# A change to a kernel

A Trainium2 kernel in raw Bass for eight cores. Each change is traced through the code before it is run; then its result is given, and at the end why.

## The inputs

From the reference program:

~~~python
kernel_name = 'mk_prb_d1_jaxref_1024_67583b'
def setup_inputs(seed: int = 0):
    np.random.seed(seed)
    _w = jnp.asarray
    def _L0_attn_setup():
        import jax, jax.numpy as jnp
        import numpy as np
        B, S, D = (4, 4096, 1024)
        key = jax.random.key(seed)
        ks = jax.random.split(key, 7)
        scale = 1.0 / np.sqrt(D)
        return {'x': jax.random.normal(ks[0], (B, S, D), dtype=jnp.float32), 'Wk': jax.random.normal(ks[1], (D, D), dtype=jnp.float32) * scale, 'bk': jax.random.normal(ks[2], (D,), dtype=jnp.float32) * scale, 'Wv': jax.random.normal(ks[3], (D, D), dtype=jnp.float32) * scale, 'bv': jax.random.normal(ks[4], (D,), dtype=jnp.float32) * scale, 'Wq': jax.random.normal(ks[5], (D, D), dtype=jnp.float32) * scale, 'bq': jax.random.normal(ks[6], (D,), dtype=jnp.float32) * scale}
    _L0_attn_in = _L0_attn_setup()
    def _L0_ffn_setup():
        import jax, jax.numpy as jnp
        import numpy as np
        import math
        D_IN = 1024
        FEATURES = (4096, 4096, 1024)
        BATCH, SEQ = (8, 2048)
        def _conn_dense(kernel_bool, x):
            w = jnp.where(kernel_bool, jnp.float32(1.0), jnp.float32(-1.0))
            return x @ w
        key = jax.random.key(seed)
        kx, kk0, kk1, kk2 = jax.random.split(key, 4)
        x = jax.random.normal(kx, (BATCH, SEQ, D_IN), dtype=jnp.float32)
        k0 = jax.random.randint(kk0, (2 * D_IN, FEATURES[0]), 0, 2).astype(jnp.bool_)
        k1 = jax.random.randint(kk1, (FEATURES[0], FEATURES[1]), 0, 2).astype(jnp.bool_)
        k2 = jax.random.randint(kk2, (FEATURES[1], FEATURES[2]), 0, 2).astype(jnp.bool_)
        s0 = jnp.asarray(1.0 / math.sqrt(2 * D_IN), dtype=jnp.float32)
        s1 = jnp.asarray(1.0 / math.sqrt(FEATURES[0]), dtype=jnp.float32)
        s2 = jnp.asarray(1.0 / math.sqrt(FEATURES[1]), dtype=jnp.float32)
        return {'x': x, 'k0': k0, 'k1': k1, 'k2': k2, 's0': s0, 's1': s1, 's2': s2}
    _L0_ffn_in = _L0_ffn_setup()
    _d = {
        "L0_attn_x": _L0_attn_in["x"],
        "L0_attn_Wk": _L0_attn_in["Wk"],
        "L0_attn_bk": _L0_attn_in["bk"],
        "L0_attn_Wv": _L0_attn_in["Wv"],
        "L0_attn_bv": _L0_attn_in["bv"],
        "L0_attn_Wq": _L0_attn_in["Wq"],
        "L0_attn_bq": _L0_attn_in["bq"],
        "L0_ffn_k0": _L0_ffn_in["k0"],
        "L0_ffn_k1": _L0_ffn_in["k1"],
        "L0_ffn_k2": _L0_ffn_in["k2"],
        "L0_ffn_s0": _L0_ffn_in["s0"],
        "L0_ffn_s1": _L0_ffn_in["s1"],
        "L0_ffn_s2": _L0_ffn_in["s2"],
    }
    _x0 = _d["L0_attn_x"]
    _d["L0_attn_x"] = jax.random.normal(jax.random.fold_in(jax.random.key(seed), 1), (4, 8192, 1024), dtype=_x0.dtype)
    del _x0
    return _d
~~~

## The kernel

This version passes the check below. Parts that the changes do not touch are left out, as marked.

~~~python
import math
import numpy as np
import ml_dtypes
from contextlib import ExitStack
import concourse.bass as bass
import concourse.mybir as mybir
from concourse.bass_utils import run_bass_kernel_spmd
from concourse.alu_op_type import AluOpType as OP
F32 = mybir.dt.float32
BF16 = mybir.dt.bfloat16
U8 = mybir.dt.uint8
U16 = mybir.dt.uint16
# ... lines 13 to 18 left out
NMB = 4
NDK = 8
TST = 512
NTC = 4
NST = 8
TC = NST * TST
# ... lines 25 to 53 left out
def cols(mb, ri):
    at = mb // 2 * 512 + ri * 256 + mb % 2 * 128
# ... lines 56 to 89 left out
for _t in range(NT):
    _stage("first", _t)
    if _t:
        _stage("last", _t - 1)
    _stage("double" if _t else "single", _t)
# ... lines 95 to 103 left out
    return kind in ("first", "single") or (kind == "double" and p == "P1")
def corners(r):
    n = sum(2 for x in range(r) if corner_by_act(x))
    return n, 2 * r - n
FINAL = {"P2": (0, 0), "P4": (1, 0), "P5": (1, 1), "P3": (0, 1)}
INNER = ((0, 0), (1, 1), (1, 0), (0, 1))
BLOCK0, BLOCKS = {}, []
for _r, (_k, _t, _x, _p) in enumerate(ROUNDS):
    BLOCK0[_r] = len(BLOCKS)
    if _k == "single":
        BLOCKS += [(_r, c) for c in INNER]
    elif _k == "double" and _p in FINAL:
        BLOCKS += [(_r, c) for c in INNER]
def blocks_before(t):
    return sum(1 for r, _ in BLOCKS if ROUNDS[r][1] < t)
RING = 4
CHUNK0, CHUNK_END = [], []
for _r, (_k, _t, _x, _p) in enumerate(ROUNDS):
    CHUNK0.append(len(CHUNK_END))
    CHUNK_END += [step_of(_r, p, 1) + 1 for p in (("P4", "P3") if _k == "first" else ORDER)]
def chunk_of(r, prod):
    if ROUNDS[r][0] == "first":
        return CHUNK0[r] + (PROD_AT[prod] >= 3)
    return CHUNK0[r] + ORDER.index(prod)
PROD_AT = {"P1": 0, "P2": 1, "P4": 2, "P7": 3, "P5": 4, "P3": 5, "P6": 6}
SUM_AT = {"P5": 0, "P6": 1, "P7": 2, "P3": 3}
DIRECT = {"P1": (0, 0), "P2": (0, 1), "P4": (1, 1)}
UNITS = ([(0, mh, m) for mh in range(4) for m in range(2)]
         + [(1, mi, kq) for mi in range(8) for kq in range(4)]
         + [(2, kh, k) for kh in range(2) for k in range(4)])
HALF0 = [2 * u if u < 8 else u + 8 for u in range(len(UNITS) + 1)]
# ... lines 135 to 144 stand in the diff
LATE = ((), (0,), (1,), (2, 3))
SECOND = [(g, p, q) for g in range(2) for p in OUTER for q in range(2)]
SECOND_SPOTS, _u = {}, 0
for _r in range(9, 16):
    for _i, _n in ((0, 0 if _r == 9 else 3 if _r < 12 else 2), (1, 1), (3, 1)):
        SECOND_SPOTS[(_r, _i)] = range(_u, min(_u + _n, len(SECOND)))
        _u = min(_u + _n, len(SECOND))
assert _u == len(SECOND)
def host_consts():
    e = np.arange(512)[:, None].astype(np.float64)
    trig = np.zeros((2, 512, 512))
    G = np.zeros((NMB, 2, 128, 512))
    c = 1.0 / (D * np.sqrt(D))
    for eo in range(2):
        m = 2.0 * np.arange(256)[None, :] + eo
        trig[eo, :, :256] = np.cos(2 * np.pi * e * m / D)
        trig[eo, :, 256:] = -np.sin(2 * np.pi * e * m / D)
        g = np.stack([2 * c * np.cos(2 * np.pi * e * m / D).T, -2 * c * np.sin(2 * np.pi * e * m / D).T])
        if eo == 0:
            trig[0, :, 256] = (-1.0) ** np.arange(512)
            g[0, 0] = c
            g[1, 0] = c * (-1.0) ** np.arange(512)
        for h in range(2):
            G[2 * eo + h] = g[:, h * 128:(h + 1) * 128]
    return (np.ascontiguousarray(trig.reshape(2 * 512, 512).astype(np.float32).astype(BF)),
            np.ascontiguousarray(G.reshape(D, 512).astype(np.float32).astype(BF)))
def build_nc():
    nc = bass.Bass("TRN2", target_bir_lowering=False)
    x_own = nc.dram_tensor("x_own", [TC, D], F32, kind="ExternalInput")
    x_extra = nc.dram_tensor("x_extra", [TC, D], F32, kind="ExternalInput")
    Wmat = nc.dram_tensor("Wmat", [N_FOLD, 128, NDK * 256], F32, kind="ExternalInput")
# ... lines 176 to 185 left out
    xnt_dram = nc.dram_tensor("xnt_dram", [NST, 128, NDK * TST], F16, kind="Internal")
# ... lines 187 to 243 left out
    s_dve = sem("s_dve")
# ... lines 245 to 279 left out
    carry = sb("carry", [128, 2 * NMB], F32)
# ... lines 281 to 287 left out
          for i in range(4)]
    singles = [pd[2][:, 0:512], pd[2][:, 512:1024], pd[3][:, 0:512], pd[3][:, 512:1024]]
    banks = [[pd[i][:, q * 512:(q + 1) * 512] for q in range(2)] for i in range(3)]
    block = es.enter_context(nc.Block())
    def layout(part, *specs):
        made, pos = {}, 0
        with ExitStack() as stack:
            for at, name, shape, dt, size in specs:
                if at * 1024 > pos:
                    stack.enter_context(nc.sbuf_tensor(f"gap_{part}_{at}", [128, at * 1024 - pos], U8))
                made[name] = stack.enter_context(nc.sbuf_tensor(name, shape, dt))
                pos = (at + size) * 1024
        return made
    la = layout("a",
                *[(4 * i, f"xring{i}", [128, D], F32, 4) for i in range(6)],
                *[(24 + 4 * i, f"wsd{i}", [128, 8 * 256], BF16, 4) for i in range(2)],
                *[(8 + 4 * i, f"xring{i}", [128, D], F32, 4) for i in range(6, 10)],
                (48, "trig", [128, 8 * 512], BF16, 8),
                (56, "xn_x", [128, 32 * D], F16, 64),
                *[(120 + 16 * i, "A" + p, [128, NDK * D], BF16, 16) for i, p in enumerate("kvq")],
                (168, "xn_f0", [128, NDK * TST], F16, 8),
                *[(176 + 8 * i, f"wtmp{i}", [128, 8 * 256], F32, 8) for i in range(2)])
    lb = layout("b",
                (32, "gram", [128, NDK * D], F16, 16),
                *[(48 + 4 * i, f"prod{i}", [128, 2 * D], BF16, 4) for i in range(2)],
                (80, "brow_k", [1, D], BF16, 2), (82, "brow_v", [1, D], BF16, 2),
                (84, "srow", [1, D], F16, 2), (86, "t16", [1, 512], BF16, 1),
                (192, "xn_t0", [128, NTC * D], F16, 8),
                (200, "xsum", [128, D], F32, 4), (204, "xsum_h", [128, D], F16, 2))
    lc = layout("c",
                (24, "z0", [128, NMB * D], BF16, 8),
# ... lines 319 to 325 stand in the diff
                (88, "squares", [128, D], BF16, 2),
                (92, "sG", [128, 8 * 512], BF16, 8),
                (100, "xn_t", [128, NTC * D], F16, 8),
                *[(108 + 4 * i, f"w8s{i}", [128, 4 * 1024], F8, 4) for i in range(2)],
                (116, "tern", [128, 4 * 1024], U8, 4),
                (176, "xn_f1", [128, NDK * TST], F16, 8),
                *[(184 + 4 * i, f"raw{i}", [128, 4 * 1024], U8, 4) for i in range(2)],
                *[(192 + 4 * i, f"sums{i}", [128, 4 * 1024], U8, 4) for i in range(2)],
                *[(200 + 3 * i, f"w8q{i}", [128, 3 * 1024], F8, 3) for i in range(2)])
    lw = layout("w", *[(8 * i, f"wtmp{i + 2}", [128, 8 * 256], F32, 8) for i in range(3)])
    SLOT0 = dict(zip(ORDER, (120, 128, 136, 144, 152, 160, 56)))
    SLOT1 = dict(zip(ORDER, (64, 24, 32, 40, 48, 72, 80)))
    ld = layout("d",
                *sorted([(at, f"r0{p}_{k}", [128, 8 * 512], F16, 8)
                         for k, slots in enumerate((SLOT0, SLOT1)) for p, at in slots.items()]
                        + [(at, f"ring{i}", [128, 4096], F8, 4) for i, at in enumerate((104, 116, 168, 172))]
                        + [(176 + 4 * i + 2 * q, f"snap{i}_{q}", [128, 512], F32, 2)
                           for i in range(2) for q in range(2)]))
    le = layout("e",
                *[(8 * i, f"xr{i}", [128, 8 * 512], F16, 8) for i in range(2)],
                (16, "xcP6", [128, 4 * 512], F16, 4), (20, "xcP7", [128, 4 * 512], F16, 4),
                *[(90 + q, f"b12_{q}", [128, 512], F16, 1) for q in range(2)],
                (100, "xcP4", [128, 4 * 512], F16, 4))
    lf = layout("f",
                *[(16 + 2 * i, f"w_{i}", [128, 512], F32, 2) for i in range(4)],
                *[(88 + 2 * i, f"stage{i}", [128, 1024], F16, 2) for i in range(2)],
                *[(92 + 2 * i, f"v_{6 + i}", [128, 512], F32, 2) for i in range(2)],
                *[(96 + 2 * i, f"w_{4 + i}", [128, 512], F32, 2) for i in range(4)],
                *[(108 + 2 * i, f"v_{i}", [128, 512], F32, 2) for i in range(4)],
                *[(184 + 4 * i, f"jit{p}", [128, 8 * 256], F16, 4) for i, p in enumerate(("P5", "P6", "P7", "P4"))],
                *[(200 + 2 * i, f"v_{4 + i}", [128, 512], F32, 2) for i in range(2)],
                (204, "stage2", [128, 1024], F16, 2))
    lg = layout("g",
                (0, "op1", [128, 5 * 2048], F16, 20), (20, "xa4", [128, D], F32, 4),
                *[(24 + 4 * i, f"xa{12 + i}", [128, D], F32, 4) for i in range(2)],
                *[(64 + 4 * i, f"xa{8 + i}", [128, D], F32, 4) for i in range(2)],
                (88, "part0", [128, D], BF16, 2),
                *[(92 + 4 * i, f"xa{i}", [128, D], F32, 4) for i in range(2)],
                (100, "xa5", [128, D], F32, 4),
                *[(108 + 4 * i, f"xa{2 + i}", [128, D], F32, 4) for i in range(2)],
                *[(120 + 4 * i, f"xa{x}", [128, D], F32, 4) for i, x in enumerate((6, 7, 10, 11))],
                (184, "op0", [128, 5 * 2048], F16, 20), (204, "part1", [128, D], BF16, 2))
    lh = layout("h",
                (92, "stage2_0", [128, 1024], F16, 2),
                (96, "da1", [128, 2 * 2048], F8, 4),
                *[(108 + 4 * i, f"d{'ab'[i]}0", [128, 2 * 2048], F8, 4) for i in range(2)],
                *[(184 + 8 * i, f"din{i}", [128, 2 * 4096], F8, 8) for i in range(2)],
                (200, "db1", [128, 2 * 2048], F8, 4))
    xring = [la[f"xring{i}"] for i in range(10)]
    wsd, wtmp, trig, xn_x = [la["wsd0"], la["wsd1"]], [la["wtmp0"], la["wtmp1"]], la["trig"], la["xn_x"]
    wtmp += [lw["wtmp2"], lw["wtmp3"], lw["wtmp4"]]
    sA = {p: la["A" + p] for p in "kvq"}
    xn_f = [la["xn_f0"], lc["xn_f1"]]
    raw_t = [lc["raw0"], lc["raw1"]]
    gram, prod = lb["gram"], [lb["prod0"], lb["prod1"]]
    brow, srow, t16 = {"k": lb["brow_k"], "v": lb["brow_v"]}, lb["srow"], lb["t16"]
    z_t = [lc["z0"], lc["z1"]]
# ... lines 383 to 389 stand in the diff
    r0 = {p: [ld[f"r0{p}_{k}"] for k in range(2)] for p in ORDER}
    xr = [le["xr0"], le["xr1"]]
    xop = {"P1": xr[0][:, 0:2048], "P2": xr[0][:, 2048:4096], "P5": xr[1][:, 0:2048], "P3": xr[1][:, 2048:4096]}
    xop |= {p: le["xc" + p][:] for p in ("P6", "P7", "P4")}
    v_acc = {c: [lf[f"v_{2 * i + q}"] for q in range(2)] for i, c in enumerate(INNER)}
    w_acc = {c: [lf[f"w_{2 * i + q}"] for q in range(2)] for i, c in enumerate(INNER)}
    jit = {p: lf["jit" + p] for p in ("P5", "P6", "P7", "P4")}
    op_t = [lg["op0"], lg["op1"]]
    OP_AT = {"P1": 0, "P7": 0, "P5": 1, "P2": 2, "P4": 2, "P3": 3, "P6": 4}
    xa, part_b = [lg[f"xa{i}"] for i in range(14)], [lg["part0"], lg["part1"]]
    din, d_a, d_b = ([lh[f"{n}{i}"] for i in range(2)] for n in ("din", "da", "db"))
    def op_tile(b, prod):
        return op_t[b][:, OP_AT[prod] * 2048:(OP_AT[prod] + 1) * 2048]
    def quarter(prod, k, th):
        return r0[prod][k][:].rearrange("p (k c) -> p k c", k=8)[:, :, th * 256:(th + 1) * 256]
    def stage_tile(n):
        if n % 3 < 2:
            return lf[f"stage{n % 3}"]
        return lf["stage2"] if ROUNDS[BLOCKS[n][0]][1] else lh["stage2_0"]
    tern, sums = lc["tern"], [lc["sums0"], lc["sums1"]]
    w8q, w8s = [lc["w8q0"], lc["w8q1"]], [lc["w8s0"], lc["w8s1"]]
    xsum, xsum_h = lb["xsum"], lb["xsum_h"]
    def own_block(t):
        return xn_t if t else lb["xn_t0"]
    def round_scale(kind):
        return {"first": s_scales[:, 8:9], "last": s_scales[:, 15:16]}.get(kind, s_scales[:, 4:5])
    def gram_done(eng):
        eng.wait_ge(s_gram, 7)
    def load_x(eng, c):
        L, j = c // NTC, c % NTC
        src, t = (x_extra, L) if L < NST else (x_own, L - NST)
        row = t * TST + j * 128
# ... lines 422 to 443 left out
    def _(sync):
        def write_own(t):
            sync.wait_ge(s_xn, 4 * (ln_own(t) + 1))
            sync.dma_start(
                xn_dram.ap()[t * TST:(t + 1) * TST, :].rearrange("(j p) d -> p j d", p=128),
                own_block(t)[:]).then_inc(s_xnw, 16)
        def transpose_own(t):
# ... lines 451 to 456 left out
            for dk in range(NDK):
                sync.dma_start(
                    xn_f[t % 2][:, dk * TST:(dk + 1) * TST],
                    xn_dram.ap()[t * TST:(t + 1) * TST, dk * 128:(dk + 1) * 128],
# ... lines 461 to 475 left out
        for i, x in enumerate((s0r, s1r, s2r, maskr)):
# ... lines 477 to 499 left out
        sync.dma_start(sG[:], Gm.ap().rearrange("(k p) j -> p k j", p=128)).then_inc(s_sg, 16)
# ... lines 501 to 506 left out
        for r, (kind, t, x, p) in enumerate(ROUNDS):
# ... lines 508 to 537 left out
        for i, c in enumerate(s_ow):
            sync.wait_ge(c, 16 * outs_before(NT, i))
    @block.tensor
    def _(te):
# ... lines 542 to 545 left out
        def gram_blocks(group, tb):
            xb = xn_x[:, tb * D:(tb + 1) * D]
            for g, (i, lo, hi, pair, at) in enumerate(group):
# ... lines 549 to 574 left out
        def bias_columns():
            te.wait_ge(s_bsd, 1)
            bank = free_bank(CH_BCOL)
            for mb in range(NMB):
                for ri in range(2):
                    for ek in range(4):
                        eo = mb // 2
                        cs = cols(mb, ri)
                        at = eo * 2048 + ek * 512 - eo * 512
                        c = 3 * (2 * mb + ri)
                        mm = te.matmul(bank[:, c:c + 3], trig[:, at + cs.start:at + cs.stop], bk[:, eo, :, ek],
                                       start=(mb + ri + ek == 0), stop=(ek == 3), skip_group_check=True)
# ... lines 587 to 638 left out
        def project(t, i):
# ... lines 640 to 642 left out
            for dk in range(NDK):
                mm = te.matmul(bank, sA[p][:, dk * D + cs.start: dk * D + cs.stop],
                               xn_f[t % 2][:, dk * TST:(dk + 1) * TST], start=(dk == 0), stop=(dk == NDK - 1))
            mm.then_inc(s_mm, 1)
        def carry_sums():
            acc = free_bank(CH_CARRY)
            def reduce(i):
                te.wait_ge(s_prod, i + 1)
                rows = slice(0, 128 if i < NDK else 1)
                for mb in range(NMB):
                    for ri in range(2):
                        cs = cols(mb, ri)
                        te.matmul(acc[:, 4 * ri + mb:4 * ri + mb + 1], prod[i % 2][rows, cs], one_t[rows, 0:1],
                                  start=(i + mb + ri == 0), stop=(i == NDK), skip_group_check=True)
                        mm = te.matmul(acc[:, 8 + mb:9 + mb], prod[i % 2][rows, D + cs.start:D + cs.stop],
# ... lines 658 to 678 left out
        def inverse(t, tci):
            q = 4 * t + tci
# ... lines 681 to 688 left out
            for eo in range(2):
                for x in range(4):
                    mb, ri = 2 * eo + x // 2, x % 2
                    at = mb * D + ri * 512 + tci * 128
                    mm = te.matmul(pair[:, eo * 512:(eo + 1) * 512], z_t[t % 2][:, at:at + 128],
                                   sG[:, (2 * mb + ri) * 512:(2 * mb + ri + 1) * 512],
# ... lines 695 to 698 left out
        for t in range(NST):
            te.wait_ge(s_xnt[t % 2], 16 * 8 * (t // 2 + 1))
            for i in range(24):
                project(t, i)
                if t >= 1 and i in (17, 21):
                    for tci in range(2):
                        inverse(t - 1, tci + (2 if i == 21 else 0))
# ... lines 706 to 765 left out
        for r, (kind, t, x, p) in enumerate(ROUNDS):
# ... lines 767 to 801 left out
            if r < len(LATE):
                for tci in LATE[r]:
                    inverse(NST - 1, tci)
    @block.scalar
    def _(sc):
        na = 0
        def own(inst):
            nonlocal na
            inst.then_inc(s_act, 1)
            na += 1
# ... lines 812 to 880 left out
        for h, bank in enumerate((pd[0][0:1, 512:1024], pd[1][0:1, 0:512])):
# ... lines 882 to 887 left out
        for b, p in enumerate("kv"):
# ... lines 889 to 897 left out
        prepare_quarters(0)
        evict_fold(11)
        evict(CH_SCOL, scol[:], singles[CH_SCOL % 4][:, 0:NDK])
        prepare(0)
        for u in range(1, 4):
            prepare_quarters(u)
            prepare(u)
            if u == 2:
                normalize(ln_own(1))
        evict(CH_CARRY, red[:], singles[CH_CARRY % 4][:, 0:12])
        def evict_proj(t, i):
            mb, pr = i // 6, i % 6
            if t >= 1 and pr == 0:
                sc.wait_ge(s_z, NMB * (t - 1) + mb + 1)
            c = 3 * (2 * mb + pr % 2) + pr // 2
            n = ch_own(t, i)
            evict(n, proj[mb][:, pr * 512:(pr + 1) * 512], singles[n % 4], bias=bcol[:, c:c + 1], scale=1.0)
        def evict_inverse(t, tci):
            q = 4 * t + tci
            pair = pd[3] if t == NST - 1 else pd[q % 2]
            sc.wait_ge(s_ifft, q + 1)
            if q >= 4:
                sc.wait_ge(s_pw[q % 4], 16 * (q // 4))
            sc.copy(eo_t[q % 4][:], pair[:, :]).then_inc(s_eo, 1)
            if q >= 1:
                sc.wait_ge(s_sq, q)
            sc.activation(squares[:], pair[:, :], AF.Square, accum_out=S_t[:, q:q + 1]).then_inc(s_sq, 1)
        for i in range(24):
            evict_proj(0, i)
            if i in (1, 6, 13, 18):
                prepare_quarters(4 + i // 6)
# ... lines 929 to 935 stand in the diff
                    normalize(ln_own(t + 1))
                if i in (17, 21):
                    for tci in range(2):
                        evict_inverse(t - 1, tci + (2 if i == 21 else 0))
                if i in at:
                    prepare(at[i])
        for i in range(2):
            sc.wait_ge(s_xts[i], 16 * (NST // 2))
        for r, (kind, t, x, p) in enumerate(ROUNDS):
            scale = round_scale(kind)
            if kind == "single" and x == 0:
                sc.wait_ge(s_r0, 16)
            if r == 4:
                sc.wait_ge(s_z, NMB * NST)
                for c in s_pw:
                    sc.wait_ge(c, 16 * NST)
            for i, (prod_, taken, held) in enumerate((("P1", s_c22, 2 * r - 2), ("P6", s_c12, 2 * r - 2),
                                                      ("P7", s_c11, 2 * r))):
                for q in range(2):
                    sc.wait_ge(s_step, step_of(r, prod_, q) + 1)
                    if held >= 0:
                        sc.wait_ge(taken, held + q + 1)
                    sc.activation(snap[i][q][:], banks[0][q], AF.Copy, scale=scale).then_inc(s_snap, 1)
                if (r, i) in SPOTS:
                    prepare(SPOTS[(r, i)])
            if corner_by_act(r):
                if kind == "single":
                    n = BLOCK0[r] + 2
                    if n >= 3:
                        sc.wait_ge(s_st[n % 3], 16 * (n // 3))
                elif kind == "double":
# ... lines 967 to 987 left out
            if r < len(LATE):
                for tci in LATE[r]:
                    evict_inverse(NST - 1, tci)
# ... lines 991 to 996 left out
    def _(v):
        nv = 0
        def own(inst):
            nonlocal nv
            inst.then_inc(s_dve, 1)
            nv += 1
            return nv
# ... lines 1004 to 1008 left out
        def statistics(L):
# ... lines 1010 to 1023 left out
            own(v.tensor_scalar(nmean[b][:], pairs[:, 0], -1.0, None, op0=OP.mult))
# ... lines 1025 to 1034 left out
        def prepare(u):
            layer, h, i = UNITS[u][0], HALF0[u], u % 2
            if layer == 0:
# ... lines 1038 to 1042 left out
                v.scalar_tensor_tensor(tern[:].bitcast(U16), raw_t[0][:].bitcast(U16), 257.0,
                                       raw_t[1][:].bitcast(U16), op0=OP.add, op1=OP.subtract).then_inc(s_tern, 1)
                v.wait_ge(s_tern, u + 1)
                src = tern[:].bitcast(U16)
            else:
# ... lines 1048 to 1051 left out
                v.tensor_scalar(q, src[:, 0:1536], -128.0, float(0xB8B8), op0=OP.mult, op1=OP.add).then_inc(s_pq, 1)
# ... lines 1053 to 1059 left out
            own(v.scalar_tensor_tensor(o1, a21, f * 0x0101, a22, op0=OP.add, op1=OP.add))
            own(v.scalar_tensor_tensor(o7, a11, f * 0x0202, a21, op0=OP.add, op1=OP.subtract))
# ... lines 1062 to 1064 left out
            v.scalar_tensor_tensor(o4, a12, f * 0x0303, o2, op0=OP.add, op1=OP.subtract).then_inc(s_pd, 1)
        def gram_rows(done, i, lo, hi, pair, at):
            v.wait_ge(s_gram, done)
            v.tensor_scalar(gram[:, i * D + lo:i * D + hi], pd[pair][:, at:at + hi - lo], GSCALE, None,
                            op0=OP.mult).then_inc(s_gv, 1)
# ... lines 1070 to 1083 left out
        for i, at in ((0, 8), (1, 7)):
            own(v.tensor_scalar(s_scales[:, at:at + 1], s_scales[:, i:i + 1], 0.0, 2.0, op0=OP.is_ge, op1=OP.mult))
        for i, val in enumerate((-4.0, -3.0, -1.0, 1.0)):
            own(v.memset(s_scales[:, 10 + i:11 + i], val))
        own(v.tensor_scalar(s_scales[:, 3:4], s_scales[:, 3:4], 1.0 / GSCALE, None, op0=OP.mult))
        v.wait_ge(s_dve, nv)
        for at in (7, 8):
            own(v.tensor_scalar(s_scales[:, at:at + 1], s_scales[:, at:at + 1], -1.0, None, op0=OP.add))
        v.wait_ge(s_dve, nv)
        own(v.tensor_scalar(s_scales[:, 4:5], s_scales[:, 7:8], C1, None, op0=OP.mult))
        own(v.scalar_tensor_tensor(s_scales[:, 0:1], s_scales[:, 0:1], 2048.0, s_scales[:, 8:9],
                                   op0=OP.mult, op1=OP.mult))
# ... lines 1096 to 1104 left out
        v.wait_ge(s_dve, nv)
        v.tensor_sub(o3[:, 1], b3[:, :, 0:4], b3[:, :, 4:8]).then_inc(s_bsd, 1)
        for n in range(2, 10):
            halves(n)
        lower_row(0, 6, 0)
        lower_row(0, 2, 768)
        halves(10)
        halves(11)
        gram_done(v)
        own(v.memset(t16[:], TC * GSCALE))
        prepare(0)
        lower_row(1, 4, 0)
        lower_row(1, 1, 512)
        def products(i):
            rows = slice(0, 128 if i < NDK else 1)
            a = sA["k"][:, i * D:(i + 1) * D] if i < NDK else brow["k"][0:1, :]
            o = prod[i % 2]
            v.wait_ge(s_q, i + 1)
            if i >= 2:
                v.wait_ge(s_red, i - 1)
            a4 = a.rearrange("p (e h c) -> p e h c", e=2, h=2)
            q4 = pd[i % 2][rows, :].rearrange("p (e h c) -> p e h c", e=2, h=2)
            o4 = o[rows, D:2 * D].rearrange("p (e h c) -> p e h c", e=2, h=2)
            own(v.tensor_mul(o[rows, 0:D], a, pd[i % 2][rows, :]))
            own(v.tensor_mul(o4[:, :, 0], a4[:, :, 1], q4[:, :, 0]))
            v.wait_ge(s_dve, nv)
            v.tensor_mul(o4[:, :, 1], a4[:, :, 0], q4[:, :, 1]).then_inc(s_prod, 1)
        for i in range(NDK + 1):
            products(i)
            if i in (0, 3, 6):
# ... lines 1135 to 1141 stand in the diff
        own(v.tensor_sub(red[:, 4:8], red[:, 0:4], red[:, 4:8]))
        own(v.tensor_copy(red[0:1, 8:9], carry[0:1, 4:5]))
        v.wait_ge(s_dve, nv)
        own(v.tensor_copy(red[0:1, 4:5], red[0:1, 0:1]))
        v.wait_ge(s_dve, nv)
        carry2 = carry[:].rearrange("p (m r) -> p r m", r=2)
        own(v.tensor_scalar(carry2[:, 0], red[:, 4:8], s_scales[:, 3:4], None, op0=OP.mult))
        own(v.tensor_scalar(carry2[:, 1], red[:, 8:12], s_scales[:, 3:4], None, op0=OP.mult))
        REAL, IMAG = slice(0, 512), slice(512, 1024)
        ROW0 = slice(0, 1)
        def elementwise(t, mb):
            k, kv, q = (proj[mb][:, i * D:(i + 1) * D] for i in range(3))
            x = mb % 2
            u, y, w = u_t[x], y_t[x], kv_t[x]
            z = z_t[t % 2][:, mb * D:(mb + 1) * D]
            v.wait_ge(s_ev, ch_own(t, 6 * mb + 5) + 1)
            v.wait_ge(s_dve, nv)
# ... lines 1159 to 1175 stand in the diff
            own(v.tensor_mul(y[:, REAL], w[:, IMAG], q[:, REAL]))
            a3 = own(v.tensor_mul(y[:, IMAG], w[:, REAL], q[:, IMAG]))
            if t >= 2:
                v.wait_ge(s_ifft, 4 * (t - 1))
            v.wait_ge(s_dve, a1)
            own(v.tensor_add(z[:, REAL], u[:, REAL], u[:, IMAG]))
            v.wait_ge(s_dve, a3)
            zs = v.tensor_sub(z[:, IMAG], y[:, REAL], y[:, IMAG])
            if mb == 0:
                own(zs)
                v.wait_ge(s_dve, nv)
                zs = v.tensor_copy(z[ROW0, :], u[ROW0, :])
            zs.then_inc(s_z, 1)
        def sums_of_xn(t):
            v.wait_ge(s_xl, 32 * (t + 1))
            if t:
                v.wait_ge(s_step, stage_end("first", t - 1))
            x00, x10, x01, x11 = xop["P1"], xop["P2"], xop["P5"], xop["P3"]
            own(v.tensor_sub(x01, x01, x00))
            v.wait_ge(s_dve, nv)
            own(v.tensor_sub(xop["P6"], x11, x01))
            v.wait_ge(s_dve, nv)
            own(v.tensor_sub(xop["P7"], xop["P6"], x00))
            v.wait_ge(s_dve, nv)
            v.tensor_sub(xop["P4"], x10, xop["P6"]).then_inc(s_xnc, 1)
        prepare(4)
        prepare(5)
        elementwise(0, 0)
        prepare(6)
        elementwise(0, 1)
        prepare(7)
# ... lines 1207 to 1209 left out
        for t in range(1, NST):
            units = list(OWN_UNITS[t])
# ... lines 1212 to 1240 left out
        def second(u):
# ... lines 1242 to 1249 left out
            own(v.tensor_tensor(s1, a21, a22, op=OP.add, saturate=False))
            own(v.tensor_tensor(s3, a11, a21, op=OP.subtract, saturate=False))
            v.wait_ge(s_dve, nv)
            v.tensor_tensor(s2, s1, a11, op=OP.subtract, saturate=False).then_inc(s_s12, 1)
            v.wait_ge(s_s12, u + 1)
            v.tensor_tensor(s4, a12, s2, op=OP.subtract, saturate=False).then_inc(s_s4, 1)
# ... lines 1256 to 1260 left out
        def quarters(t, g, p, part):
            r = ROUND0[("double", t)] + 7 * g + OUTER.index(p)
            first = g == 0 and p == "P1"
            if first and part == "P5":
# ... lines 1265 to 1268 left out
            elif not first:
                v.wait_ge(s_step, step_of(r - 1, part, 1) + 1)
            n = 4 * (14 * (t - 1) + 7 * g + OUTER.index(p))
            o = jit[part][:].rearrange("p (k c) -> p k c", k=8)
            if part == "P5":
                op = v.tensor_sub(o, quarter(p, 0, 1), quarter(p, 0, 0))
            elif part == "P6":
                v.wait_ge(s_jit, n + 1)
                op = v.tensor_sub(o, quarter(p, 1, 1), jit["P5"][:].rearrange("p (k c) -> p k c", k=8))
            elif part == "P7":
# ... lines 1279 to 1286 left out
        def operand(t, n, part):
# ... lines 1288 to 1290 left out
            if part == "P5":
                v.wait_ge(s_ol[b], 16 * (ops_before(t, n, b) + 1))
                op = v.tensor_sub(op_tile(b, "P5"), op_tile(b, "P5"), op_tile(b, "P1"))
            elif part == "P6":
                v.wait_ge(s_op, done + 1)
                op = v.tensor_sub(op_tile(b, "P6"), op_tile(b, "P3"), op_tile(b, "P5"))
            elif part == "P7":
# ... lines 1298 to 1310 left out
        def add_attention(t, job):
# ... lines 1312 to 1317 left out
            if apart(t, a, i):
                own(v.tensor_tensor(o[:], o[:], xa[y][:], op=OP.add))
            v.wait_ge(s_pr[job % 2], 16 * (4 * t + job // 2 + 1))
            v.wait_ge(s_dve, nv)
            for h in range(2):
                own(v.scalar_tensor_tensor(o[:, h * 512:(h + 1) * 512], pt[:, 0:512], inv[:, at:at + 1],
                                           o[:, h * 512:(h + 1) * 512], op0=OP.mult, op1=OP.add))
            v.wait_ge(s_dve, nv)
            own(v.scalar_tensor_tensor(o[:, 0:512], pt[:, 512:1024], inv[:, at:at + 1], o[:, 0:512],
                                       op0=OP.mult, op1=OP.add))
            v.wait_ge(s_dve, nv)
            v.scalar_tensor_tensor(o[:, 512:1024], pt[:, 512:1024], ninv[:, at:at + 1], o[:, 512:1024],
                                   op0=OP.mult, op1=OP.add).then_inc(s_pad, 1)
        def round_first(r, t, pair):
# ... lines 1332 to 1334 left out
            b = {p: [r0[p][m // 8][:, at[q]] for q, m in enumerate(ms)] for p in ORDER}
# ... lines 1336 to 1342 left out
            for i, (si, bk, prod_, done, dst) in enumerate((
                    (0, 1, "P2", s_c11, b["P1"]), (2, 2, "P5", s_c22, b["P3"]),
                    (1, 2, "P3", s_c12, [b12[0][:], b12[1][:]]))):
                for q in range(2):
                    on_corner(r, prod_, q)
                    on_snap(r, si, q)
                    v.scalar_tensor_tensor(dst[q], banks[bk][q], scale, snap[si][q][:],
                                           op0=OP.mult, op1=OP.add).then_inc(done, 1)
# ... lines 1351 to 1371 left out
        def round_single(r):
            scale = s_scales[:, 4:5]
            for i, (si, bk, prod_, done, j) in enumerate(((0, 1, "P2", s_c11, 0), (2, 2, "P5", s_c22, 1),
# ... lines 1375 to 1377 left out
                for q in range(2):
                    on_corner(r, prod_, q)
                    on_snap(r, si, q)
                    v.scalar_tensor_tensor(o[:, :, q], banks[bk][q].rearrange("p (a c) -> p a c", a=2), scale,
                                           snap[si][q][:].rearrange("p (a c) -> p a c", a=2),
                                           op0=OP.mult, op1=OP.add).then_inc(done, 1)
# ... lines 1384 to 1388 left out
        def round_double(r, t, g, p):
# ... lines 1390 to 1400 left out
            def gather(c, si, done, q):
# ... lines 1402 to 1404 left out
                if p in FINAL and p != "P5":
                    own(v.tensor_tensor(s[:], s[:], acc[c][q][:], op=OP.add))
                elif p == "P6":
                    own(v.tensor_tensor(va[:], va[:], s[:], op=OP.add))
                elif p == "P7":
                    own(v.tensor_tensor(wa[:], va[:], s[:], op=OP.add))
                return nv
            def settle(c, si, bk, prod_, done, q, since):
# ... lines 1413 to 1415 left out
                if p == "P1":
                    v.scalar_tensor_tensor(va[:], bank, scale, s[:], op0=OP.mult, op1=OP.add).then_inc(done, 1)
                elif p == "P6":
                    v.scalar_tensor_tensor(va[:], bank, scale, va[:], op0=OP.mult, op1=OP.add).then_inc(done, 1)
                elif p == "P7":
                    v.scalar_tensor_tensor(wa[:], bank, scale, wa[:], op0=OP.mult, op1=OP.add).then_inc(done, 1)
                elif p == "P5":
                    o = stage_tile(n + INNER.index(c))
                    own(v.scalar_tensor_tensor(s[:], bank, scale, s[:], op0=OP.mult, op1=OP.add))
                    v.wait_ge(s_dve, nv)
                    own(v.tensor_tensor(o[:, q * 512:(q + 1) * 512], s[:], wa[:], op=OP.add))
                    v.wait_ge(s_dve, nv)
                    v.tensor_tensor(va[:], va[:], s[:], op=OP.add).then_inc(done, 1)
                else:
                    o = stage_tile(n + INNER.index(c))
                    v.scalar_tensor_tensor(o[:, q * 512:(q + 1) * 512], bank, scale, s[:],
                                           op0=OP.mult, op1=OP.add).then_inc(done, 1)
            def corner(q):
# ... lines 1434 to 1437 left out
                if p == "P6":
                    v.scalar_tensor_tensor(va[:], bank, scale, va[:], op0=OP.mult, op1=OP.add).then_inc(s_c21v, 1)
                elif p == "P7":
                    v.scalar_tensor_tensor(wa[:], bank, scale, va[:], op0=OP.mult, op1=OP.add).then_inc(s_c21v, 1)
                else:
                    o = stage_tile(n + 2)[:, q * 512:(q + 1) * 512]
                    op = v.scalar_tensor_tensor(o, bank, scale, acc[(1, 0)][q][:], op0=OP.mult, op1=OP.add)
                    if p == "P5":
                        own(op)
                        v.wait_ge(s_dve, nv)
                        op = v.scalar_tensor_tensor(va[:], bank, scale, va[:], op0=OP.mult, op1=OP.add)
# ... lines 1449 to 1493 left out
        def round_last(r, t, n):
# ... lines 1495 to 1504 left out
            def collect(c, si, q):
# ... lines 1506 to 1509 left out
                own(v.tensor_tensor(o, o, snap[si][q][:], op=OP.add))
                return nv
            def finish(c, bk, prod_, done, q, since):
# ... lines 1513 to 1516 left out
                v.scalar_tensor_tensor(o, banks[bk][q], cs, more, op0=OP.mult, op1=OP.add).then_inc(done, 1)
# ... lines 1518 to 1543 left out
            elif t + 1 < NT:
                for part in ("P5", "P6", "P7", "P4"):
                    quarters(t + 1, 0, "P1", part)
            for q in range(2):
                finish((0, 1), 2, "P3", s_c12, q, late[q])
        for r, (kind, t, x, p) in enumerate(ROUNDS):
            if r == ROUND0[("single", 0)]:
# ... lines 1551 to 1553 left out
                own(v.tensor_scalar(inv, S_t[:], 1024.0 * math.sqrt(2.0), 1e-9, op0=OP.mult, op1=OP.add))
# ... lines 1555 to 1557 left out
                own(v.tensor_scalar(ninv, inv, -1.0, None, op0=OP.mult))
# ... lines 1559 to 1569 left out
    def _(g):
        def sum_tokens(e):
            for tb in range(4 * e, 4 * e + 4):
# ... lines 1573 to 1576 left out
                else:
                    g.wait_ge(s_xs, tb)
                    g.tensor_tensor(xsum[:], xsum[:], xb, op=OP.add).then_inc(s_xs, 1)
# ... lines 1580 to 1601 left out
                if u == FIRST_UNITS - 1:
                    load_raw(u + 2)
                g.wait_ge(s_pa0, u + 1)
            else:
                g.wait_ge(s_pq, u + 1 - FIRST_UNITS)
            g.dma_start(dst[:, 0:3], w8q[u % 2][:].rearrange("p (r k) -> p r k", r=3)).then_inc(s_po[u % 2], 16)
            if layer and u + 2 < len(UNITS):
                load_raw(u + 2)
            g.wait_ge(s_pa, u + 1)
            g.dma_start(dst[:, 3:7], w8s[u % 2][:].rearrange("p (r k) -> p r k", r=4)).then_inc(s_ps[u % 2], 16)
        def store_inverse(t, tci):
            q = 4 * t + tci
            g.wait_ge(s_eo, q + 1)
            g.dma_start(partial_dram.ap()[q * 128:(q + 1) * 128, :], eo_t[q % 4][:]).then_inc(s_pw[q % 4], 16)
        def load_tokens(t):
            for th in range(2):
                g.wait_ge(s_xts[th], 16 * (t + 1))
                g.dma_start(xr[th][:], xnt_dram.ap()[2 * t + th]).then_inc(s_xl, 16)
        load_raw(0)
        for u in range(FIRST_UNITS):
            store_unit(u)
        for t in range(1, NST):
            units = list(OWN_UNITS[t])
            if t == NST - 1:
                g.wait_ge(s_xnw, 16 * NST)
                g.wait_ge(s_xn, NTC * N_LN)
                load_tokens(0)
            for u in units[:-1]:
                store_unit(u)
            for tci in range(2):
                store_inverse(t - 1, tci)
            store_unit(units[-1])
            for tci in range(2, 4):
                store_inverse(t - 1, tci)
        for tci in range(4):
            store_inverse(NST - 1, tci)
        def load_second(u):
            grp, p, q = SECOND[u]
            if u >= 2:
                g.wait_ge(s_s4, u - 1)
            src = w1c.ap().rearrange("(f m) r p c -> m r p f c", f=2)[2 * grp + q, PROD_AT[p]]
            g.dma_start(din[u % 2][:].rearrange("p (f c) -> p f c", f=2), src).then_inc(s_dl[u % 2], 16)
        def second(u):
            grp, p, q = SECOND[u]
            b = u % 2
            dst = w1d.ap()[grp, PROD_AT[p]].rearrange("j p c -> p j c")[:, :, q * 2048:(q + 1) * 2048]
            g.wait_ge(s_s12, u + 1)
            g.dma_start(dst[:, 0:2], d_a[b][:].rearrange("p (j c) -> p j c", j=2)).then_inc(s_da[b], 16)
            g.wait_ge(s_s4, u + 1)
            g.dma_start(dst[:, 2:4], d_b[b][:].rearrange("p (j c) -> p j c", j=2)).then_inc(s_db[b], 16)
            if u + 2 < len(SECOND):
                load_second(u + 2)
        def store_block(n):
            r, c = BLOCKS[n]
            kind, t, x, p = ROUNDS[r]
            if kind == "single" and c == (1, 0):
                g.wait_ge(s_c21a, corners(r)[0] + 2)
            else:
                g.wait_ge(s_blk, 1 + sum(not (ROUNDS[y][0] == "single" and d == (1, 0)) for y, d in BLOCKS[:n]))
            if kind == "single":
                f, m = x // 4, x % 4
                at = (2 * c[0] + c[1]) * 2048 + (4 * f + 2 * (m % 2)) * 256
                dst = r1d.ap()[t, :, m // 2].rearrange("a p c -> p a c")[:, :, at:at + 512]
                g.dma_start(dst, stage_tile(n)[:].rearrange("p (a c) -> p a c", a=2)).then_inc(s_st[n % 3], 16)
            else:
                kh, th = FINAL[p]
                f, tq = c
                at = (2 * kh + th) * 2048 + 4 * f * 256
                g.dma_start(r1d.ap()[t, tq, x, :, at:at + 1024], stage_tile(n)[:]).then_inc(s_st[n % 3], 16)
        def blocks_stored(upto):
# ... lines 1672 to 1724 left out
                load_part(t, job)
        for r, (kind, t, x, p) in enumerate(ROUNDS):
            if kind == "single":
                if x == 0:
                    g.wait_ge(s_step, stage_end("first", 0))
                    load_tokens(1)
                for i in range(4):
                    if (r, i) in SPOTS:
                        store_unit(SPOTS[(r, i)])
                    store_block(BLOCK0[r] + i)
                    if (r, i) == (9, 0):
                        units_stored(g, len(UNITS))
                        g.wait_ge(s_ifft, 4 * NST)
                        load_second(0)
                        load_second(1)
                    for u in SECOND_SPOTS.get((r, i), ()):
                        second(u)
            elif kind == "double":
                if x == 0 and p == "P1" and t + 1 < NT:
                    g.wait_ge(s_step, stage_end("last", t - 1))
                    load_tokens(t + 1)
                if p in FINAL:
                    for i in range(4):
                        store_block(BLOCK0[r] + i)
                if t == NT - 1 and x == 1 and p == "P4":
                    g.wait_ge(s_step, stage_end("last", t - 1))
                    blocks_stored(BLOCK0[ROUND0[("double", t)] + 7])
                    load_operands(t, 0)
                    for job in range(8):
                        load_xa(t, job)
            elif kind == "first" and t == 0:
                for i in range(4):
                    if (r, i) in SPOTS:
                        store_unit(SPOTS[(r, i)])
            elif kind == "first" and x == 0:
                before_last(t - 1)
            elif kind == "last" and t < NT - 1:
                if x == 0:
                    g.wait_ge(s_step, stage_end("first", t + 1))
                    load_operands(t, 1)
                    load_xa(t, 4)
                    load_xa(t, 5)
                    load_part(t, 2)
                    load_part(t, 3)
                    load_operands(t, 2)
                elif x == 1:
                    load_part(t, 4)
                    load_part(t, 5)
                    load_operands(t, 3)
                    store_out(t, 0)
                    load_xa(t, 6)
                    load_xa(t, 7)
                elif x == 2:
                    load_part(t, 6)
                    load_part(t, 7)
                else:
                    store_out(t, 1)
            elif kind == "last":
                if x == 0:
                    before_last(t)
                    load_operands(t, 2)
                    load_part(t, 2)
                    load_part(t, 3)
                elif x == 1:
                    load_operands(t, 3)
                    load_part(t, 4)
                    load_part(t, 5)
# ... lines 1792 to 1799 left out
def kernel(L0_attn_x, L0_attn_Wk, L0_attn_bk, L0_attn_Wv, L0_attn_bv,
# ... lines 1801 to 1829 left out
    for c in range(8):
        b, h = c // 2, c % 2
        im = dict(common)
# ... lines 1833 to 1844 left out
~~~

## The check

Each version is built for the chip and then run in the instruction-level simulator with its race detector on. The run must end, and the outputs must be finite and agree with the reference within bounds. A version can fail by a data race, a semaphore race, a deadlock, NaN or inf, wrong values, a read of memory that it has not written, or a refusal by the build. The simulator fills memory that was never written with NaN and refuses most reads of bytes that still belong to an earlier tile.

## Change 1, to the kernel above

~~~diff
--- before.py
+++ after.py
@@ -135,10 +135,10 @@
 FIRST_UNITS = 8
 OWN_UNITS, _u = {}, FIRST_UNITS
 for _t in range(1, NST):
-    _n = 4 if _t == NST - 1 else 5
+    _n = 4
     OWN_UNITS[_t] = range(_u, _u + _n)
     _u += _n
-_places = ((5, 3), (6, 3), (7, 3), (8, 0), (8, 1), (8, 3), (9, 0))
+_places = tuple((r, 3) for r in range(8)) + ((8, 0), (8, 1), (8, 2), (8, 3), (9, 0))
 SUM_SPOTS = {p: _u + i for i, p in enumerate(_places[:-1])}
 SPOTS = {p: _u + i for i, p in enumerate(_places[1:])}
 assert _u + len(SPOTS) == len(UNITS)
@@ -319,7 +319,6 @@
                 *[(32 + 2 * i, f"u{i}", [128, D], BF16, 2) for i in range(2)],
                 *[(36 + 2 * i, f"y{i}", [128, D], BF16, 2) for i in range(2)],
                 *[(40 + 2 * i, f"kv{i}", [128, D], BF16, 2) for i in range(2)],
-                (44, "ones", [128, TST], BF16, 1),
                 (48, "z1", [128, NMB * D], BF16, 8),
                 *[(56 + 6 * i, f"proj{i}", [128, 3 * D], BF16, 6) for i in range(NMB)],
                 *[(80 + 2 * i, f"eo{i}", [128, D], BF16, 2) for i in range(4)],
@@ -383,7 +382,7 @@
     u_t, y_t, kv_t = ([lc[f"{n}{i}"] for i in range(2)] for n in ("u", "y", "kv"))
     proj = [lc[f"proj{i}"] for i in range(NMB)]
     eo_t = [lc[f"eo{i}"] for i in range(4)]
-    squares, ones_t, sG, xn_t = lc["squares"], lc["ones"], lc["sG"], lc["xn_t"]
+    squares, sG, xn_t = lc["squares"], lc["sG"], lc["xn_t"]
     ring = [ld[f"ring{i}"] for i in range(RING)]
     b12 = [le["b12_0"], le["b12_1"]]
     snap = [[ld[f"snap{i}_{q}"] for q in range(2)] for i in (0, 1, 0)]
@@ -929,7 +928,7 @@
             if i in (4, 9, 15, 21):
                 prepare(4 + i // 6)
         for t in range(1, NST):
-            at = dict(zip((5, 8, 11, 15, 19), OWN_UNITS[t]))
+            at = dict(zip((5, 9, 14, 19), OWN_UNITS[t]))
             for i in range(24):
                 evict_proj(t, i)
                 if i == 1 and t + 1 < NST:
@@ -1135,7 +1134,6 @@
                 prepare(1 + i // 3)
             if i == 4:
                 statistics(ln_own(1))
-        own(v.memset(ones_t[:], 1.0))
         v.wait_ge(s_ev, CH_CARRY + 1)
         own(v.tensor_copy(carry[:, 4:8], red[:, 4:8]))
         v.wait_ge(s_dve, nv)
@@ -1159,17 +1157,18 @@
             a1 = own(v.tensor_mul(u[:], k, kv))
             own(v.tensor_mul(y[:, REAL], k[:, REAL], kv[:, IMAG]))
             a3 = own(v.tensor_mul(y[:, IMAG], k[:, IMAG], kv[:, REAL]))
+            if mb == 0:
+                v.wait_ge(s_dve, nv)
+                own(v.tensor_copy(y[ROW0, REAL], u[ROW0, IMAG]))
+                own(v.memset(y[ROW0, IMAG], 0.0))
+                v.wait_ge(s_dve, nv)
+                a1 = a3 = own(v.memset(u[ROW0, IMAG], 0.0))
             v.wait_ge(s_dve, a1)
-            own(v.tensor_sub(w[:, REAL], u[:, REAL], u[:, IMAG]))
+            own(v.tensor_tensor_scan(w[:, REAL], u[:, REAL], u[:, IMAG],
+                                     carry[:, 2 * mb:2 * mb + 1], op0=OP.add, op1=OP.subtract))
             v.wait_ge(s_dve, a3)
-            own(v.tensor_add(w[:, IMAG], y[:, REAL], y[:, IMAG]))
-            v.wait_ge(s_dve, nv)
-            if mb == 0:
-                own(v.tensor_copy(w[ROW0, :], u[ROW0, :]))
-                v.wait_ge(s_dve, nv)
-            for h, part in enumerate((REAL, IMAG)):
-                own(v.tensor_tensor_scan(w[:, part], ones_t[:], w[:, part],
-                                         carry[:, 2 * mb + h:2 * mb + h + 1], op0=OP.mult, op1=OP.add))
+            own(v.tensor_tensor_scan(w[:, IMAG], y[:, REAL], y[:, IMAG],
+                                     carry[:, 2 * mb + 1:2 * mb + 2], op0=OP.add, op1=OP.add))
             v.wait_ge(s_dve, nv)
             own(v.tensor_copy(carry[:, 2 * mb:2 * mb + 2], w[:].rearrange("p (r c) -> p c r", r=2)[:, 511]))
             a1 = own(v.tensor_mul(u[:], w[:], q))
~~~

### Trace

Step 1. The hunks in order.
- Hunk 1: `_n` becomes 4 for every t. `_places` becomes (0,3)..(7,3), (8,0), (8,1), (8,2), (8,3), (9,0). This shifts `OWN_UNITS`, `SUM_SPOTS` and `SPOTS`.
- Hunk 2: drops the tile `ones` at 44 KiB in layout c.
- Hunk 3: drops the name `ones_t`.
- Hunk 4: the ScalarE unit points per own tile become (5, 9, 14, 19).
- Hunk 5: drops the memset of `ones_t`.
- Hunk 6: `elementwise` forms w by scans straight from u and y, with a row-0 fix first when mb is 0. It touches u, y, w, `carry` and `s_dve`.

Step 2. Unit counts. `UNITS` holds 8 + 32 + 8 = 48. The old total is 8 + 6*5 + 4 = 42, plus 6 spots, giving 48. The new total is 8 + 7*4 = 36, plus 12 spots from 13 places, giving 48. The assert holds. `SUM_SPOTS` maps (0,3) to 36, (1,3) to 37, (2,3) to 38, and so on to (8,3) for 47. `SPOTS` maps (1,3) to 36, (2,3) to 37, (3,3) to 38, and so on to (9,0) for 47.

Step 3. Hunks 2, 3 and 5. With `ones` gone, kv1 ends at 44 KiB and `z1` starts at 48. The `layout` helper fills the difference with a gap tile, so no address moves. The printed users of `ones_t` are the two removed scans and the memset. The memset increments `s_dve` through `own`, which counts `nv` itself, so later waits shift with it.

Step 4. Hunk 6, arithmetic. Does the new scan give the same sums? With op0 add and op1 subtract the state becomes (u_re + state) - u_im, starting at the carry column; the old one cumulated u_re - u_im. The imaginary scan gives y_re + state + y_im, as before. For mb 0 the old row 0 of w was u row 0 in both halves. The new code copies u imag into y real, zeroes y imag and zeroes u imag, so row 0 cumulates u_re and u_im separately. The same numbers result.

Step 5. Hunk 6, ordering. The skill page on VectorE says its pipeline drain does not protect a read-after-write on the same engine. After the multiplies `v.wait_ge(s_dve, nv)` stands before the row copy. A second such wait stands before `own(v.memset(u[ROW0, IMAG], 0.0))`, so the copy has read u by then. `a1 = a3 =` that memset's count, and the first scan waits for a1, which covers every earlier increment. The wait on `nv` before the carry copy covers both scans. All inputs start at partition 0. This hunk closes.

Step 6. Where do units 36 onward now run, and what does each engine pass first? GpSimd order as printed: the t loop ends with t = 7, `units` = 32..35. It stores 32, 33, 34, then inverses of tile 6, then 35, then more inverses. Then comes `for tci in range(4): store_inverse(NST - 1, tci)`. Only after that does the loop over `ROUNDS` begin, with `store_unit(36)` at (1,3).

Step 7. What do those four stores wait on? `g.wait_ge(s_eo, q + 1)` with q = 28, 29, 30, 31. The increments come from `evict_inverse(NST - 1, tci)` on ScalarE under `if r < len(LATE)`. `LATE = ((), (0,), (1,), (2, 3))`, so q = 30 and 31 come at the end of round 3. GpSimd therefore stores nothing of unit 36 before ScalarE ends round 3. In the old code the first such store was at (6,3), after round 3.

Step 8. What is held back by that? `load_raw(u + 2)` is called inside `store_unit(u)`. Store 34 loads raw 36, store 35 loads raw 37, store 36 loads raw 38. The only other printed calls are `load_raw(0)` and the one under `u == FIRST_UNITS - 1`. There are two raw tiles, so raw 38 goes into the tile of unit 36. It cannot be loaded before GpSimd gets past `store_inverse(7, 3)`.

Step 9. Who needs unit 38's data? VectorE prepares by `SUM_SPOTS`: unit 36 in round 0, 37 in round 1, 38 in round 2. Units 36 and 37 have their raw data and their buffers, last used by 34 and 35, whose stores are already issued. Unit 38 needs raw 38, and it rewrites the w8q tile that store 36 must send out first (`w8q[u % 2]`). The head of VectorE's `prepare` and its spot lookup in the rounds are left out. Still, a version that does not wait there would read the wrong unit, so the passing code must hold a wait for the load. VectorE then stops in round 2.

Step 10. Could ScalarE reach the end of round 3 without VectorE? In round 3 the third snap is `("P7", s_c11, 2 * r)`, held = 6, so it waits for `s_c11` at 7 and 8. `s_c11` gets two increments per round, in `round_first` by `.then_inc(done, 1)`; rounds 0 to 2 give 6. The seventh belongs to VectorE's round 3, which lies after `prepare(38)`. So ScalarE stops at snap i = 2 of round 3, ahead of its `LATE` block.

Step 11. Does another path break the ring? VectorE waits for raw 38, GpSimd's load of raw 38 waits for `s_eo` 31 and 32, ScalarE's `s_eo` waits for `s_c11` 7, and `s_c11` 7 waits for VectorE. Each queue runs in order, and no printed line issues the load elsewhere. The ring closes on every schedule. ScalarE's own `prepare(38)` at (3,3) is a further candidate, its place being among left-out lines.

Step 12. Remaining places. Hunk 4 gives four points for four units. The late users of 108 to 116 and 184 to 206 KiB start after (9,0) as before, since the last unit keeps that place. The new key (8,2) is covered on ScalarE by the loop over i = 0..2 and on GpSimd by `range(4)`; VectorE's lookup is left out.

Step 13. Weighing. The scan rewrite holds. The unit moves put stores of rounds 1 to 3 behind stores that await the end of round 3, while VectorE needs the first of those units cleared by round 2. The forecast is a hang in rounds 2 and 3, certain on every schedule if VectorE's unseen wait is as its data demands.

Verdict before the run: it deadlocks (chance of passing: 6 in 100).

### Result

The version deadlocked.

~~~text
DeadlockException: Deadlock detected!
simulate(): machine quiescent with 5 timeline(s) still parked — deadlock:
  Core 0: PL waits for ACT, ACT waits for DVE, DVE waits for PL.
  Core 0: PL is stuck at I-33028 (EventSemaphore, just before kernel.py:1614): s_eo (Sem193) is 30 and must be >= 31. ACT I-23083 (TensorCopy, kernel.py:920) would add 1, but comes 15 instructions after I-23068, where ACT is stuck; 1 more instruction would add to it.
  Core 0: ACT is stuck at I-23068 (EventSemaphore, just before kernel.py:957): s_c11 (Sem215) is 6 and must be >= 7. DVE I-26769 (TensorScalarPtr, kernel.py:1348) would add 1, but comes 12 instructions after I-26757, where DVE is stuck; 189 more instructions would add to it.
  Core 0: DVE is stuck at I-26757 (EventSemaphore, just before kernel.py:1051): s_pl0 (Sem119) is 368 and must be >= 384. PL I-33035 (DMACopy, kernel.py:1589) would add 16, but comes 7 instructions after I-33028, where PL is stuck; 4 more instructions would add to it.
  Core 0: PE is stuck at I-5021 (EventSemaphore, just before kernel.py:732): s_snap (Sem198) is 22 and must be >= 23. ACT I-23069 (Activation, kernel.py:957) would add 1, but comes 1 instruction after I-23068, where ACT is stuck; 565 more instructions would add to it.
  Core 0: SP is stuck at I-298 (EventSemaphore, just before kernel.py:519): s_step (Sem186) is 52 and must be >= 54. PE I-5025 (Matmult, kernel.py:732) would add 1, but comes 4 instructions after I-5021, where PE is stuck; 1319 more instructions would add to it.
~~~

## Trying a fix

Step 11 found this ring: PL awaits `s_eo` 31, ACT `s_c11` 7, DVE `s_pl0` 384, which is raw 38. The repair stores each late inverse after its own round's unit, so `load_raw(38)` in `store_unit(36)` precedes all four stores.

~~~diff
--- before.py
+++ after.py
@@ -1633,6 +1633,4 @@
             for tci in range(2, 4):
                 store_inverse(t - 1, tci)
-        for tci in range(4):
-            store_inverse(NST - 1, tci)
         def load_second(u):
             grp, p, q = SECOND[u]
@@ -1756,4 +1754,7 @@
                     if (r, i) in SPOTS:
                         store_unit(SPOTS[(r, i)])
+                if r < len(LATE):
+                    for tci in LATE[r]:
+                        store_inverse(NST - 1, tci)
             elif kind == "first" and x == 0:
                 before_last(t - 1)
~~~

Raw 38 now depends on VectorE's unit 36 from round 0, not on `s_eo`. All four inverses are still stored once, in order, and the last follows unit 38, so ScalarE's `s_pw` wait at round 4 can end. The new risk is that wait now also resting on ScalarE's `prepare(38)`, likely in round 3; the left-out lookups and the new place (8, 2) could hide a second fault. Passing is the likelier outcome. Chance of passing: 80 in 100.

The patched version passed the check.

The run confirms that the build passes the simulator with the moves of units and the scan rewrite in place; the patched version was not run on a chip. The patch cures the ring and gives up no part of the change, though stores q = 30 and 31 now queue behind `store_unit(37)` and `store_unit(38)`. The forecast's "not on `s_eo`" is too wide: tile 6's stores still put `s_eo` 28 ahead of load 38.

## Why change 1 failed

A queue that runs in order must issue a load before any wait whose increment depends on that load's consumer; that rule comes from the code's own order. Before the change the early inverse loop was harmless, because VectorE's first spot unit, 42, came at (5, 3), after the round that ends `LATE`. A chip would hang too (not run): the code's waits form a cycle, and the skill pages give these queues as strict FIFO.

The trace in hindsight. The forecast was right, by the true ring. Steps 7 to 11 decided it. Step 9 rested on left-out lines for VectorE's wait in `prepare`, and step 13 made the verdict depend on it; the `s_pl0` wait in the message settles that. The candidate in step 11, ScalarE's `prepare(38)` at (3, 3), was not where ScalarE stopped; the patched version keeps that spot. The scan rewrite that step 5 closed stands unaltered in the patched version. Step 4's "The same numbers result" is too strong: the old code rounded each difference or sum to BF16 in `w` before the scan read it, and the new scans read `u` and `y` directly, so the numbers agree only up to rounding, which the check's bounds allow.

To carry over. When work is moved to earlier rounds, follow each in-order queue from its last issued load to the moved unit, and check that no wait ahead of that unit's load needs an increment that comes only after the unit has been consumed, be it in a later round or later in the same one.
